# A change to a kernel

A Trainium2 kernel in raw Bass. Each change is traced through the code before it is run; then its result is given, and at the end why.

## The inputs

From the reference program:

~~~python
kernel_name = 'mk_conv_seq_d1_conv_nhwc192_r2_188ace'
~~~

The reference program's inputs, by name, type and shape:

~~~text
x: float32 [8, 64, 64, 96]
L0_conv_u_w: float32 [288, 96]
L0_conv_u_b: float32 [288]
L0_conv_v_w: float32 [288, 96]
L0_conv_v_b: float32 [288]
L0_conv_o_w: float32 [96, 288]
L0_conv_o_b: float32 [96]
L0_conv_rpe1_pos_w: float32 [256, 1]
L0_conv_rpe1_pos_b: float32 [256]
L0_conv_rpe1_lw: float32 [3, 256, 256]
L0_conv_rpe1_lb: float32 [3, 256]
L0_conv_rpe1_out_w: float32 [288, 256]
L0_conv_rpe1_out_b: float32 [288]
L0_conv_rpe2_pos_w: float32 [256, 1]
L0_conv_rpe2_pos_b: float32 [256]
L0_conv_rpe2_lw: float32 [3, 256, 256]
L0_conv_rpe2_lb: float32 [3, 256]
L0_conv_rpe2_out_w: float32 [288, 256]
L0_conv_rpe2_out_b: float32 [288]
~~~

## The kernel

This version passes the check below. Parts that the changes do not touch are left out, as marked.

~~~python
import concourse.bass as bass
from concourse import mybir
from contextlib import ExitStack
IMAGES, HEIGHT, WIDTH, E = 8, 64, 64, 96
D = 288
RPE, LAYERS = 256, 3
EPS = 1e-8
TINY = 1e-30
P = 128
NB = 4
STEPS = HEIGHT // 2
HALVES = IMAGES // NB
ALL_STEPS = HALVES * STEPS
KE = E + 1
NCH = D // E
GROUP = 32
GROUPS = D // GROUP
UNIT = 8
GU = GROUP // UNIT
UNITS = D // UNIT
HALF_UNITS = 2 * UNITS
RC = RPE // P
TOK = NB * P
CH = 4
NORMS = (CH, 2)
ROOT_GUESS = 0x1FBD1DF5
LAG_V, LAG_O = 2, 3
def tno_kernel(nc, x, u_wT, u_b, v_wT, v_b, o_wT, o_b, pos_w, pos_b, lwT, lb, out_wT, out_b, out):
    f32, f32r, i32 = mybir.dt.float32, mybir.dt.float32r, mybir.dt.int32
    ALU, ACT, AX = mybir.AluOpType, mybir.ActivationFunctionType, mybir.AxisListType
    ctx = ExitStack()
    with ctx:
        base = -(-nc.sbuf_base // 32) * 32
        def place(name, shape, offset, dtype=f32):
            return nc.alloc_sbuf_tensor_at(name, shape, dtype, offset=base + offset)
        V_BYTES = STEPS * D * NB * 4
        v = place("v", [P, STEPS, D, NB], 0)
        w_raw = place("w_raw", [KE, 2, D], 0)
        x_all = place("x_all", [P, STEPS, NB, E], V_BYTES - STEPS * NB * E * 4)
# ... lines 40 to 56 stand in the diff
        r_ow = place("r_ow", [P, 2, RC, D], R)
        r_pos = place("r_pos", [P, P], R + 4608)
        r_ones = place("r_ones", [P, P], R + 5120)
        r_h = place("r_h", [P, 2, RC, P], R + 5632)
        r_sq = place("r_sq", [P, 2, RC, P], R + 7680)
        r_in = place("r_in", [P, 2, RC, P], R + 9728)
        r_diag = place("r_diag", [P, 2, P], R + 11776)
        r_a = place("r_a", [P, 2, D], R + 12800)
        r_ob = place("r_ob", [1, 2, D], R + 15104)
# ... lines 66 to 79 stand in the diff
        U_BANK = [0, 1, 2]
        Y_BANK = [4, 5, 3]
        X_BANK, O_BANK = 6, 7
        v_dram = nc.dram_tensor("v_dram", (HALVES, STEPS, P, D * NB), f32, kind="Internal").ap()
        y_dram = nc.dram_tensor("y_dram", (HALVES, STEPS, P, D * NB), f32, kind="Internal").ap()
        a_dram = nc.dram_tensor("a_dram", (2, UNITS, P, UNIT), f32, kind="Internal").ap()
        def by_column(dram, half):
            return dram[half].rearrange("t (q k w) m -> k (t q) w m", q=2, k=2)
        def sem(name):
            return ctx.enter_context(nc.semaphore(name))
        x_all_loaded = sem("x_all_loaded")
        weights_loaded, wo_loaded, rpe_loaded = sem("weights_loaded"), sem("wo_loaded"), sem("rpe_loaded")
        zeroed, consts_ready, positions = sem("zeroed"), sem("consts_ready"), sem("positions")
        dve_chain, norm_chain = sem("dve_chain"), sem("norm_chain")
        rpe_squared, rpe_summed, rpe_diag = sem("rpe_squared"), sem("rpe_summed"), sem("rpe_diag")
        rpe_spread, rpe_normed, rpe_layer = sem("rpe_spread"), sem("rpe_normed"), sem("rpe_layer")
        a_ready, a_stored = sem("a_ready"), sem("a_stored")
        xn_loaded, squared, norms_summed, norms_ready = (
            sem("xn_loaded"), sem("squared"), sem("norms_summed"), sem("norms_ready"))
        xa_loaded = [sem(f"xa_loaded{k}") for k in range(2)]
        xb_loaded = [sem(f"xb_loaded{k}") for k in range(CH)]
        x_scaled, x_transposed, xh_ready, xl_ready = (
            sem("x_scaled"), sem("x_transposed"), sem("xh_ready"), sem("xl_ready"))
        x_projected = sem("x_projected")
        rows_set = sem("rows_set")
        v_first = sem("v_first")
        v_ready, v_stored = sem("v_ready"), sem("v_stored")
        u_part, u_ready = sem("u_part"), sem("u_ready")
        ysum_loaded = [sem(f"ysum_loaded{k}") for k in range(2)]
        ysum_ready, y_transposed, g_ready = sem("ysum_ready"), sem("y_transposed"), sem("g_ready")
        o_projected, o_ready = sem("o_projected"), sem("o_ready")
        o_stored = [sem(f"o_stored{k}") for k in range(CH)]
# ... lines 112 to 118 stand in the diff
            engine.wait_ge(semaphore, count)
        def xs_a(half, t):
# ... lines 121 to 141 stand in the diff
            def load_x_all(c):
                wait(sp, x_all_loaded, 16 * c)
                sp.dma_start(x_all[:, CH * c:CH * (c + 1)].rearrange("p s n e -> p s (n e)"),
# ... lines 145 to 148 left out
            sp.dma_start(w_raw[0:E, 0], v_wT).then_inc(weights_loaded, 16)
            sp.dma_start(w_raw[E:KE, 0], v_b).then_inc(weights_loaded, 16)
            sp.dma_start(w_raw[0:E, 1], u_wT).then_inc(weights_loaded, 16)
            sp.dma_start(w_raw[E:KE, 1], u_b).then_inc(weights_loaded, 16)
            load_x_all(1)
            sp.dma_start(r_lb[:], lb).then_inc(rpe_loaded, 16)
# ... lines 155 to 162 left out
            sp.dma_start(wo[E:KE, 0, 0:E], o_b).then_inc(wo_loaded, 16)
            def store_a():
                sp.wait_ge(a_ready, 2)
                for n in range(2):
                    sp.dma_start(a_dram[n].rearrange("u k c -> k u c"),
                                 r_a[:, n].rearrange("p (u c) -> p u c", c=UNIT)).then_inc(a_stored, 16)
            def load_a(t, r):
                sp.wait_ge(x_transposed, xs_a(1, t) - 3)
                sp.dma_start(x_a[:, r % 2].rearrange("p n e -> p (n e)"),
                             x[bass.ds(STEPS + t, 1)].rearrange("s p m -> p (s m)")).then_inc(xa_loaded[r % 2], 16)
            def load_norms(j):
                wait(sp, norms_summed, STEPS // NORMS[0] + j)
                sp.dma_start(x_n[:].rearrange("p (s n) e -> p s (n e)", n=NB),
                             x[bass.ds(STEPS + NORMS[1] * j, NORMS[1])].rearrange("s p m -> p s m")
                             ).then_inc(xn_loaded, 16)
            def store_v(half, t):
# ... lines 179 to 214 stand in the diff
                def store_yh(group, slot, n):
                    sp.wait_ge(conv_out, HALF_UNITS * half + n)
# ... lines 217 to 255 stand in the diff
                                load_norms(2 * c + (r // 2 + 1))
                            if not first or r >= LAG_V:
                                store_v(1, CH * c + (r - LAG_V))
                        if not first or r >= LAG_O:
# ... lines 260 to 268 stand in the diff
            phase_c(1)
            phase_b(1, False)
            for r in range(CH):
                sp.wait_ge(o_stored[r], 16 * HALVES * STEPS // CH)
        @block.gpsimd
        def _(pool):
            nc.gpsimd.memset(ident[:], 0.0).then_inc(zeroed, 1)
# ... lines 276 to 283 left out
            def scale(half, t, source, target):
                factor = rn[:, bass.ds((STEPS * half + t) * NB, NB)].unsqueeze(2).to_broadcast([P, NB, E])
                nc.gpsimd.tensor_tensor(out=target, in0=source, in1=factor, op=ALU.mult).then_inc(x_scaled, 1)
# ... lines 287 to 294 left out
            def square(source, target):
                nc.gpsimd.tensor_tensor(out=target, in0=source, in1=source, op=ALU.mult).then_inc(squared, 1)
            def square_a0(c, r):
                if r == 0:
                    pool.wait_ge(x_all_loaded, 16 * (c + 1))
                    wait(pool, norms_summed, c)
                square(x_all[:, bass.ds(CH * c + r, 1)].rearrange("p s n e -> p (s n) e"),
                       x_sq[:, NB * r:NB * (r + 1)])
            def square_a1(j):
                pool.wait_ge(xn_loaded, 16 * (j + 1))
                square(x_n[:], x_n[:])
            def scale_b(half, t, c, r):
                back = xs_b(half, t) - (3 if half == 0 else 1)
# ... lines 308 to 332 stand in the diff
                        pool.wait_ge(ysum_loaded[r % 2], 16 * (STEPS // 2) * half + 32 * c + (16 * (r // 2) + 16))
                        nc.gpsimd.tensor_tensor(out=ysum[:, r % 2].rearrange("p c n -> p (c n)"),
                                                in0=ysum[:, r % 2].rearrange("p c n -> p (c n)"),
                                                in1=v[:, bass.ds(t, 1)].rearrange("p s c n -> p (s c n)"),
                                                op=ALU.add).then_inc(ysum_ready, 1)
                        if with_a:
                            if r % 2 == 0 and not (last and r == CH - 2):
                                square_a1(2 * c + (r // 2 + 1))
                            scale_a1(t, c, r)
                        if r < CH - 1:
                            scale_b(half, t + 1, c, r + 1)
                        elif not last:
# ... lines 345 to 351 stand in the diff
        @block.scalar
        def _(act):
            def high(xs, r):
                act.wait_ge(x_transposed, xs + 1)
                wait(act, x_projected, xs - 1)
                nc.scalar.copy(xh[0:E, r % 2], ps[0:E, X_BANK]).then_inc(xh_ready, 1)
            def silu_v(half, t, xs):
                for q in range(2):
# ... lines 360 to 363 left out
                    else:
                        act.wait_ge(x_projected, xs + 1)
# ... lines 366 to 369 left out
            def silu_u(half, t, xs):
                for k in range(NCH):
                    if k < NCH - 1:
                        act.wait_ge(u_part, (NCH - 1) * (STEPS * half + t) + (k + 1))
                    else:
                        act.wait_ge(x_projected, xs + 1)
                    wait(act, g_ready, NCH * (STEPS * half + t) - (NCH - 1 - k))
                    nc.scalar.activation(ut[:, k], ps[0:E, U_BANK[k]], ACT.Silu).then_inc(u_ready, 1)
            high(xs_a(0, 0), 0)
            def phase_a(c, first, last):
                for r in range(CH):
                    t = CH * c + r
                    if not (last and r == CH - 1):
                        high(xs_a(0, t + 1), r + 1)
                    silu_v(0, t, xs_a(0, t))
            chunks(act, phase_a)
            def phase_c(half):
                def evacuate(n, u, target):
                    act.wait_ge(conv_done, HALF_UNITS * half + n + 1)
                    nc.scalar.copy(target, ps[:, 2 * u:2 * u + 2].rearrange(
                        "p k (c t n) -> p t (k c) n", c=NB, t=STEPS)).then_inc(conv_out, 1)
                def rows(group, n):
                    for u in range(GU):
# ... lines 393 to 397 left out
            def phase_b(half, with_a):
                high(xs_b(half, 0), 0)
                def body(c, first, last):
                    for r in range(CH):
                        t = CH * c + r
                        more = not (last and r == CH - 1)
                        if with_a:
                            high(xs_a(1, t), 1)
                            silu_u(half, t, xs_b(half, t))
                            if more:
                                high(xs_b(half, t + 1), 0)
                            silu_v(1, t, xs_a(1, t))
                        else:
                            if more:
                                high(xs_b(half, t + 1), r + 1)
                            silu_u(half, t, xs_b(half, t))
                chunks(act, body)
# ... lines 415 to 419 left out
        def _(dve):
            links = [0]
            def link(instruction):
# ... lines 423 to 459 stand in the diff
                            small[k]().then_inc(norm_chain, 1)
# ... lines 461 to 500 stand in the diff
            for n in range(2):
                for c in range(RC):
# ... lines 503 to 518 stand in the diff
                    dve.wait_ge(stage_loaded[u], count)
# ... lines 520 to 526 stand in the diff
                def rows(group, n):
                    for u in range(GU):
                        pair(u, n + u, loads(n))
                def columns(group, slot, n):
                    for u in range(GU):
# ... lines 532 to 540 stand in the diff
                        t = CH * c + r
                        m = STEPS * half + t
                        more = not (last and r == CH - 1)
                        if with_a:
                            low(xs_a(1, t), 1)
                        elif more:
                            low(xs_b(half, t + 1), r + 1)
                        wait(dve, o_projected, m - 1)
                        for k in range(NCH):
                            dve.wait_ge(u_ready, NCH * m + (k + 1))
                            dve.wait_ge(y_transposed, NCH * m + (k + 1))
                            nc.vector.tensor_tensor(out=g[0:E, r % 2, k], in0=ps[0:E, Y_BANK[k]], in1=ut[:, k],
                                                    op=ALU.mult).then_inc(g_ready, 1)
                        if not first or r > 0:
                            add_x(m - 1, (r - 1) % CH)
                        if with_a:
                            if more:
                                low(xs_b(half, t + 1), 0)
                            if not (last and r >= CH - 2):
                                j = 2 * c + (r // 2 + 1)
                                norms(((0, 1), (2,))[r % 2], STEPS + 2 * j, NORMS[1], x_n[:], STEPS // NORMS[0] + j)
                chunks(dve, body)
                add_x(STEPS * half + STEPS - 1, CH - 1)
            def add_x(m, r):
                dve.wait_ge(o_projected, m + 1)
                nc.vector.tensor_tensor(out=x_b[:, r], in0=ps[:, O_BANK].rearrange("p (n e) -> p n e", n=NB)[:, :, 0:E],
                                        in1=x_b[:, r], op=ALU.add).then_inc(o_ready, 1)
# ... lines 568 to 573 left out
        def _(pe):
            def rpe_part(layer, r):
                if r == 0:
# ... lines 577 to 579 left out
                    pe.wait_ge(rpe_squared, layer + 1)
                    for n in range(2):
                        for c in range(RC):
# ... lines 583 to 595 stand in the diff
                            for o in range(RC):
                                for c in range(RC):
                                    last = nc.tensor.matmul(ps[:, 5, (RC * n + o) * P:(RC * n + o + 1) * P],
# ... lines 599 to 605 left out
                    last.then_inc(rpe_layer, 1)
            def transpose_x(xs, tile):
                pe.wait_ge(x_scaled, xs + 1)
                wait(pe, xl_ready, xs)
                for n in range(NB):
                    last = nc.tensor.transpose(ps[0:E, X_BANK, n * P:(n + 1) * P], tile[:, n], ident[:])
                last.then_inc(x_transposed, 1)
# ... lines 613 to 627 left out
            def project_u(half, t, xs, r):
                pe.wait_ge(xl_ready, xs + 1)
                wait(pe, u_ready, NCH * (STEPS * half + t))
                if half == 0:
                    pe.wait_ge(v_ready, 2 * STEPS + 2 * t)
                for k in range(NCH):
                    for s, (xp, wp) in enumerate(SPLIT):
                        last = nc.tensor.matmul(ps[0:E, U_BANK[k]], wu[:, wp, k * E:(k + 1) * E], (xh, xl)[xp][:, r % 2],
                                                start=(s == 0), stop=(s == len(SPLIT) - 1))
                    last.then_inc(u_part if k < NCH - 1 else x_projected, 1)
# ... lines 638 to 648 left out
            def project_out(m, r):
                pe.wait_ge(g_ready, NCH * (m + 1))
                wait(pe, o_ready, m)
# ... lines 652 to 656 left out
                last.then_inc(o_projected, 1)
            pe.wait_ge(consts_ready, 1)
            pe.wait_ge(rows_set, 2)
            transpose_x(xs_a(0, 0), x_a0[:, 0])
            def phase_a(c, first, last):
                for r in range(CH):
                    t = CH * c + r
                    if not (last and r == CH - 1):
                        transpose_x(xs_a(0, t + 1), x_a0[:, (r + 1) % CH])
# ... lines 666 to 677 stand in the diff
                    for j in range(UNIT):
                        last = nc.tensor.matmul(ps[:, 2 * u + j // NB, (j % NB) * P:(j % NB + 1) * P],
                                                toep[:, u, j], operand(j), start=True, stop=True)
# ... lines 681 to 686 stand in the diff
                    pe.wait_ge(vh_loaded[slot], 32 * loads * half + 16 * (group - slot) + 32)
                    for u in range(GU):
                        unit(n + u, u, lambda j: vh[:, slot, :, u * UNIT + j, :])
                groups(pe, rows, columns)
# ... lines 691 to 698 stand in the diff
                        m = STEPS * half + t
                        more = not (last and r == CH - 1)
                        transpose_y(half, t, r)
# ... lines 702 to 714 stand in the diff
            phase_c(0)
            phase_b(0, True)
            phase_c(1)
# ... lines 718 to 747 left out
~~~

## The check

Each version is built for the chip and then run in the instruction-level simulator with its race detector on. The run must end, and the outputs must be finite and agree with the reference within bounds. A version can fail by a data race, a semaphore race, a deadlock, NaN or inf, wrong values, a read of memory that it has not written, or a refusal by the build. The simulator fills memory that was never written with NaN and refuses most reads of bytes that still belong to an earlier tile.

## Change 1, to the kernel above

~~~diff
--- before.py
+++ after.py
@@ -40,17 +40,17 @@
         HB = STEPS * GROUP * NB * 4
         vh = place("vh", [P, 2, STEPS, GROUP, NB], V_BYTES)
         toep = place("toep", [P, GU, UNIT, P], V_BYTES + 2 * HB)
-        stage = place("stage", [P, 2, 64 * UNIT], V_BYTES + 2 * HB + 16384)
+        stage = [place(f"stage{k}", [P, 64 * UNIT], V_BYTES + 2 * HB + 18432 - 2048 * k) for k in range(2)]
         region_end = V_BYTES + 2 * HB + 16384 + 4096
-        g = place("g", [KE, 2, NCH, TOK], V_BYTES)
-        xh = place("xh", [KE, 2, TOK], V_BYTES + 12288, f32r)
-        xl = place("xl", [KE, 2, TOK], V_BYTES + 16384, f32r)
-        xn_b = place("xn_b", [P, 2, NB, E], V_BYTES + 20480)
-        x_a = place("x_a", [P, 2, NB, E], V_BYTES + 23552)
+        ysum = place("ysum", [P, 2, D, NB], V_BYTES)
+        x_a = place("x_a", [P, 2, NB, E], V_BYTES + 12288)
+        xh = place("xh", [KE, 2, TOK], V_BYTES + 18432, f32r)
+        xl = place("xl", [KE, 2, TOK], V_BYTES + 22528, f32r)
         x_b = place("x_b", [P, CH, NB, E], V_BYTES + 26624)
-        ut = place("ut", [E, NCH, TOK], V_BYTES + 32768)
-        ysum = place("ysum", [P, 2, D, NB], V_BYTES + 38912)
-        x_a0 = place("x_a0", [P, CH, NB, E], V_BYTES + 20480)
+        g = place("g", [KE, 2, NCH, TOK], V_BYTES + 32768)
+        ut = place("ut", [E, NCH, TOK], V_BYTES + 45056)
+        xn_b = [place("xn_b0", [P, NB, E], V_BYTES + 16384), place("xn_b1", [P, NB, E], V_BYTES + 51200)]
+        x_a0 = place("x_a0", [P, CH, NB, E], V_BYTES + 12288)
         x_sq = place("x_sq", [P, CH * NB, E], V_BYTES + 26624)
         r_lw = place("r_lw", [P, 2, LAYERS, RC, RPE], V_BYTES)
         R = V_BYTES + 32768
@@ -66,14 +66,13 @@
         r_posi = place("r_posi", [P, P], R + 17408, i32)
         r_pw = place("r_pw", [P, 2, 2, RC], R + 17920)
         r_lb = place("r_lb", [P, 2, LAYERS, RC], R + 17952)
-        r_tmp = place("r_tmp", [P, 4, 2], R + 18016)
         wv = place("wv", [KE, 2, D], region_end, f32r)
         wu = place("wu", [KE, 2, D], region_end + 2304, f32r)
         wo = place("wo", [KE, NCH, P], region_end + 4608)
         ident = place("ident", [P, P], region_end + 6144)
         rn = place("rn", [P, ALL_STEPS * NB], region_end + 6656)
         x_n = place("x_n", [P, NORMS[1] * NB, E], region_end + 7680)
-        n_tmp = place("n_tmp", [P, 4, CH * NB], region_end + 10752)
+        n_tmp = place("n_tmp", [P, 3, CH * NB + 2], region_end + 10752)
         assert base + region_end + 11008 <= nc.sbuf_usable_end
         ps = ctx.enter_context(nc.psum_tensor("ps", [P, 8, 512], f32))
         V_BANK = [0, 2]
@@ -112,7 +111,8 @@
         stage_loaded = [sem(f"stage_loaded{k}") for k in range(GU)]
         toep_zeroed, toep_ready = sem("toep_zeroed"), sem("toep_ready")
         vh_loaded = [sem(f"vh_loaded{k}") for k in range(2)]
-        conv_done, conv_out, yh_stored = sem("conv_done"), sem("conv_out"), sem("yh_stored")
+        conv_done, conv_out = sem("conv_done"), sem("conv_out")
+        yh_stored = [sem(f"yh_stored{k}") for k in range(2)]
         def wait(engine, semaphore, count):
             if isinstance(count, int) and count <= 0:
                 return
@@ -121,21 +121,30 @@
             return t if half == 0 else STEPS + 1 + 2 * t
         def xs_b(half, t):
             return STEPS + 2 * t if half == 0 else 3 * STEPS + t
-        def chunks(engine, body, alone=1, after=None):
+        def chunks(engine, body, alone=1, after=None, tail=1):
             for c in range(alone):
                 body(c, c == 0, False)
             if after:
                 after()
-            with engine.Fori(alone, STEPS // CH - 1) as c:
+            with engine.Fori(alone, STEPS // CH - tail) as c:
                 body(c, False, False)
-            body(STEPS // CH - 1, False, True)
+            for c in range(STEPS // CH - tail, STEPS // CH):
+                body(c, False, c == STEPS // CH - 1)
+        def row_unit(group):
+            return GU + 2 * GU * (group - 1)
+        def column_unit(group):
+            return 2 * GU + 2 * GU * group
         def groups(engine, row_block, column_block):
             row_block(0, 0)
-            with engine.Fori(0, (GROUPS - 1) // 2) as i:
+            with engine.Fori(0, (GROUPS - 3) // 2) as i:
                 for k in range(2):
                     row_block(2 * i + (k + 1), GU + 2 * GU * (2 * i + k))
                     column_block(2 * i + k, k, 2 * GU + 2 * GU * (2 * i + k))
-            column_block(GROUPS - 1, (GROUPS - 1) % 2, GU + 2 * GU * (GROUPS - 1))
+            row_block(GROUPS - 2, row_unit(GROUPS - 2))
+            column_block(GROUPS - 3, 0, column_unit(GROUPS - 3))
+            column_block(GROUPS - 2, 1, column_unit(GROUPS - 3) + GU)
+            row_block(GROUPS - 1, column_unit(GROUPS - 3) + 2 * GU)
+            column_block(GROUPS - 1, 0, column_unit(GROUPS - 3) + 3 * GU)
         block = ctx.enter_context(nc.Block())
         @block.sync
         def _(sp):
@@ -179,36 +188,39 @@
                 sp.wait_ge(v_ready, 2 * (STEPS * half + t) + 2)
                 sp.dma_start(v_dram[half, bass.ds(t, 1)].rearrange("s p m -> p (s m)"),
                              v[:, bass.ds(t, 1)].rearrange("p s c n -> p (s c n)")).then_inc(v_stored, 16)
-            def load_b(half, t, r, first):
-                if half or not first:
-                    sp.wait_ge(o_stored[r], 16 * (STEPS // CH) * half + t * 4 - 4 * r)
+            def load_xb(half, t, r):
                 sp.dma_start(x_b[:, r].rearrange("p n e -> p (n e)"),
                              x[bass.ds(STEPS * half + t, 1)].rearrange("s p m -> p (s m)")).then_inc(xb_loaded[r], 16)
-                wait(sp, y_transposed, NCH * (STEPS * half + t - 1))
+            def load_ysum(half, t, r):
                 sp.dma_start(ysum[:, r % 2].rearrange("p c n -> p (c n)"),
                              y_dram[half, bass.ds(t, 1)].rearrange("s p m -> p (s m)")).then_inc(ysum_loaded[r % 2], 16)
             def store_out(half, t, r):
                 sp.wait_ge(o_ready, STEPS * half + t + 1)
                 sp.dma_start(out[bass.ds(STEPS * half + t, 1)].rearrange("s p m -> p (s m)"),
                              x_b[:, r].rearrange("p n e -> p (n e)")).then_inc(o_stored[r], 16)
+            def load_toep(half, axis, unit, u, n):
+                e = u % 2
+                wait(sp, toep_ready, 2 * (HALF_UNITS * half + n - GU) + 2)
+                src = a_dram[axis, bass.ds(unit, 1)].rearrange("u k c -> (u k) c")[0:1]
+                runs = bass.AP(src.tensor, src.offset, [[UNIT, 64], [1, 64 * UNIT]])
+                sp.dma_start(stage[u // 2][64 * e:64 * e + 64], runs).then_inc(stage_loaded[u], 16)
+            def toeps(half, axis, group, n, units=range(GU)):
+                for u in units:
+                    load_toep(half, axis, group * GU + u, u, n + u)
+            def after_networks():
+                store_a()
+                sp.wait_ge(a_stored, 32)
+                toeps(0, 0, 0, 0)
             def phase_a(c, first, last):
                 for r in range(CH):
                     store_v(0, CH * c + r)
-            chunks(sp, phase_a, LAYERS + 1, store_a)
+            chunks(sp, phase_a, LAYERS + 2, after_networks)
             load_norms(0)
             def phase_c(half):
-                sp.wait_ge(a_stored, 32)
-                for k in range(CH if half else 0):
-                    sp.wait_ge(o_stored[k], 16 * (STEPS // CH) * half)
-                wait(sp, x_projected, (STEPS * 3) * half)
-                def load_toep(axis, unit, u, n):
-                    e = u % 2
-                    wait(sp, toep_ready, 2 * (HALF_UNITS * half + n - GU) + 2)
-                    src = a_dram[axis, bass.ds(unit, 1)].rearrange("u k c -> (u k) c")[0:1]
-                    runs = bass.AP(src.tensor, src.offset, [[UNIT, 64], [1, 64 * UNIT]])
-                    sp.dma_start(stage[64 * e:64 * e + 64, u // 2], runs).then_inc(stage_loaded[u], 16)
                 def load_vh(group, slot):
                     for k in range(2):
+                        if not (isinstance(group, int) and group < 2):
+                            sp.wait_ge(yh_stored[k], 16 * GROUPS * half + 16 * (group - 1))
                         sp.dma_start(vh[64 * k:64 * k + 64, slot].rearrange("p w c n -> p w (c n)"),
                                      by_column(v_dram, half)[k][:, :, bass.ds(group * (GROUP * NB), GROUP * NB)]
                                      ).then_inc(vh_loaded[slot], 16)
@@ -217,39 +229,55 @@
                     for k in range(2):
                         sp.dma_start(by_column(y_dram, half)[k][:, :, bass.ds(group * (GROUP * NB), GROUP * NB)],
                                      vh[64 * k:64 * k + 64, slot].rearrange("p w c n -> p w (c n)")
-                                     ).then_inc(yh_stored, 16)
-                def toeps(axis, group, n):
-                    for u in range(GU):
-                        load_toep(axis, group * GU + u, u, n + u)
-                toeps(0, 0, 0)
+                                     ).then_inc(yh_stored[k], 16)
+                def all_stored(count):
+                    for k in range(2):
+                        sp.wait_ge(yh_stored[k], 16 * (GROUPS * half + count))
+                toeps(half, 0, 1, GU)
                 sp.wait_ge(v_stored, 16 * STEPS * (half + 1))
+                if half:
+                    for k in range(CH):
+                        sp.wait_ge(o_stored[k], 16 * (STEPS // CH))
+                    sp.wait_ge(x_projected, STEPS * 3)
                 load_vh(0, 0)
-                toeps(0, 1, GU)
                 load_vh(1, 1)
-                toeps(1, 0, 2 * GU)
-                toeps(0, 2, 3 * GU)
-                done = 2 * GROUPS * 16 * half
-                def later(group, slot, last=False):
+                toeps(half, 1, 0, 2 * GU)
+                toeps(half, 0, 2, 3 * GU)
+                def later(group, slot):
                     n = GU + 2 * GU * (group - 1)
-                    toeps(1, group - 1, n + GU)
+                    toeps(half, 1, group - 1, n + GU)
                     store_yh(group - 2, slot, n)
-                    if not last:
-                        toeps(0, group + 1, n + 2 * GU)
-                    sp.wait_ge(yh_stored, done + 32 * (group - 1))
+                    toeps(half, 0, group + 1, n + 2 * GU)
                     load_vh(group, slot)
-                with sp.Fori(0, (GROUPS - 3) // 2) as i:
+                with sp.Fori(0, (GROUPS - 5) // 2) as i:
                     for k in range(2):
                         later(2 * i + (2 + k), k)
-                later(GROUPS - 1, (GROUPS - 1) % 2, True)
-                toeps(1, GROUPS - 1, GU + 2 * GU * (GROUPS - 1))
-                store_yh(GROUPS - 2, (GROUPS - 2) % 2, GU + 2 * GU * (GROUPS - 1))
-                store_yh(GROUPS - 1, (GROUPS - 1) % 2, HALF_UNITS)
-                sp.wait_ge(yh_stored, done + 32 * GROUPS)
+                later(GROUPS - 3, 0)
+                n = row_unit(GROUPS - 2)
+                toeps(half, 1, GROUPS - 3, n + GU)
+                store_yh(GROUPS - 4, 1, n)
+                toeps(half, 1, GROUPS - 2, n + 2 * GU)
+                load_vh(GROUPS - 2, 1)
+                toeps(half, 0, GROUPS - 1, n + 3 * GU)
+                store_yh(GROUPS - 3, 0, n + 2 * GU)
+                toeps(half, 1, GROUPS - 1, n + 4 * GU)
+                load_vh(GROUPS - 1, 0)
+                store_yh(GROUPS - 2, 1, n + 3 * GU)
+                all_stored(GROUPS - 1)
+                for r in range(CH):
+                    load_xb(half, r, r)
+                store_yh(GROUPS - 1, 0, HALF_UNITS)
+                all_stored(GROUPS)
             def phase_b(half, with_a):
                 def body(c, first, last):
                     for r in range(CH):
                         t = CH * c + r
-                        load_b(half, t, r, first)
+                        if not first:
+                            sp.wait_ge(o_stored[r], 16 * (STEPS // CH) * half + 16 * c)
+                            load_xb(half, t, r)
+                        if not first or r >= 2:
+                            sp.wait_ge(y_transposed, NCH * (STEPS * half + t - 1))
+                        load_ysum(half, t, r)
                         if with_a:
                             load_a(t, r)
                             if r % 2 == 0 and not (last and r == CH - 2):
@@ -260,9 +288,14 @@
                             store_out(half, CH * c + (r - LAG_O), (r - LAG_O) % CH)
                 chunks(sp, body)
                 if with_a:
-                    for t in range(STEPS - LAG_V, STEPS):
-                        store_v(1, t)
-                for t in range(STEPS - LAG_O, STEPS):
+                    store_v(1, STEPS - 2)
+                    sp.wait_ge(x_transposed, xs_b(0, STEPS - 1) + 1)
+                    toeps(1, 0, 0, 0, range(2))
+                    store_out(half, STEPS - 3, (STEPS - 3) % CH)
+                    sp.wait_ge(g_ready, NCH * STEPS)
+                    toeps(1, 0, 0, 0, range(2, GU))
+                    store_v(1, STEPS - 1)
+                for t in range(STEPS - LAG_O + with_a, STEPS):
                     store_out(half, t, t % CH)
             phase_c(0)
             phase_b(0, True)
@@ -308,25 +341,40 @@
                 if not (isinstance(t, int) and t < 2):
                     pool.wait_ge(x_transposed, back)
                 pool.wait_ge(xb_loaded[r], 16 * (STEPS // CH) * half + 16 * c + 16)
-                scale(half, t, x_b[:, r], xn_b[:, r % 2])
-            for r in range(CH):
-                square_a0(0, r)
+                scale(half, t, x_b[:, r], xn_b[r % 2][:])
+            for c in range(2):
+                for r in range(CH):
+                    square_a0(c, r)
             def phase_a(c, first, last):
                 for r in range(CH):
                     scale_a0(CH * c + r, c, r)
-                    if not last:
-                        square_a0(c + 1, r)
-            chunks(pool, phase_a)
+                    if not (isinstance(c, int) and c >= STEPS // CH - 2):
+                        for k in ((), (0,), (1,), (2, 3))[r]:
+                            square_a0(c + 2, k)
+            chunks(pool, phase_a, tail=2)
+            def zero_toep(half):
+                for u in range(GU):
+                    for k in range(2):
+                        nc.gpsimd.memset(toep[64 * k:64 * k + 64, u, :, 64 - 64 * k:P - 64 * k], 0.0).then_inc(toep_zeroed, 1)
+                        pool.wait_ge(toep_zeroed, 2 * GU * half + 2 * u + k + 1)
+            pool.wait_ge(a_stored, 32)
+            pool.wait_ge(x_scaled, STEPS)
+            zero_toep(0)
             square_a1(0)
-            def zero_toep(half):
+            def phase_b(half, with_a):
                 for k in range(2):
-                    nc.gpsimd.memset(toep[64 * k:64 * k + 64, :, :, 64 - 64 * k:P - 64 * k], 0.0).then_inc(toep_zeroed, 1)
-                    pool.wait_ge(toep_zeroed, 2 * half + k + 1)
-            pool.wait_ge(a_stored, 32)
-            pool.wait_ge(squared, CH * (STEPS // CH) + 1)
-            zero_toep(0)
-            def phase_b(half, with_a):
+                    pool.wait_ge(yh_stored[k], 16 * (GROUPS * half + GROUPS - 1))
+                if half == 0:
+                    pool.wait_ge(squared, CH * (STEPS // CH) + 1)
+                nc.gpsimd.memset(xh[E:KE].bitcast(f32), 1.0).then_inc(rows_set, 1)
+                pool.wait_ge(rows_set, 3 * half + 3)
+                nc.gpsimd.memset(xl[E:KE].bitcast(f32), 0.0).then_inc(rows_set, 1)
+                pool.wait_ge(rows_set, 3 * half + 4)
                 scale_b(half, 0, 0, 0)
+                pool.wait_ge(x_scaled, xs_b(half, 0) + 1)
+                pool.wait_ge(conv_done, HALF_UNITS * (half + 1))
+                nc.gpsimd.memset(g[E:KE, :, 0], 1.0).then_inc(rows_set, 1)
+                pool.wait_ge(rows_set, 3 * half + 5)
                 def body(c, first, last):
                     for r in range(CH):
                         t = CH * c + r
@@ -345,7 +393,7 @@
                             scale_b(half, t + 1, c + 1, 0)
                 chunks(pool, body)
             phase_b(0, True)
-            pool.wait_ge(g_ready, NCH * STEPS)
+            pool.wait_ge(o_projected, STEPS)
             pool.wait_ge(x_scaled, 3 * STEPS)
             zero_toep(1)
             phase_b(1, False)
@@ -423,37 +471,35 @@
                 links[0] += 1
                 instruction.then_inc(dve_chain, 1)
                 dve.wait_ge(dve_chain, links[0])
-            def inverse(target, total, root, inv, source, scale):
-                ts = nc.vector.tensor_scalar
-                steps = [lambda: ts(total, source, scale, None, ALU.mult),
-                         lambda: ts(root.bitcast(i32), total.bitcast(i32), 1, None, ALU.logical_shift_right),
-                         lambda: ts(root.bitcast(i32), root.bitcast(i32), float(ROOT_GUESS), None, ALU.add),
-                         lambda: ts(root, root, 2.0, None, ALU.mult),
-                         lambda: ts(total, total, 2.0, None, ALU.mult)]
+            def inverse(total, root, inv):
+                ts, stt = nc.vector.tensor_scalar, nc.vector.scalar_tensor_tensor
+                steps = [lambda: ts(root.bitcast(i32), total.bitcast(i32), 1, None, ALU.logical_shift_right),
+                         lambda: ts(root.bitcast(i32), root.bitcast(i32), float(ROOT_GUESS), None, ALU.add)]
                 for _ in range(3):
                     steps += [lambda: nc.vector.reciprocal(inv, root),
-                              lambda: nc.vector.tensor_tensor(out=inv, in0=inv, in1=total, op=ALU.mult),
-                              lambda: nc.vector.scalar_tensor_tensor(out=root, in0=root, scalar=0.5, in1=inv,
-                                                                     op0=ALU.mult, op1=ALU.add)]
-                return steps + [lambda: ts(root, root, 0.5, EPS, ALU.mult, ALU.add),
-                                lambda: nc.vector.reciprocal(target, root)]
+                              lambda: stt(out=inv, in0=inv, scalar=0.5, in1=total, op0=ALU.mult, op1=ALU.mult),
+                              lambda: stt(out=root, in0=root, scalar=0.5, in1=inv, op0=ALU.mult, op1=ALU.add)]
+                return steps + [lambda: ts(root, root, EPS, None, ALU.add)]
             dve.wait_ge(weights_loaded, 4 * 16)
             for n, w in enumerate((wv, wu)):
                 link(nc.vector.tensor_copy(w[:, 0], w_raw[:, n]))
                 link(nc.vector.tensor_tensor(out=w[:, 1], in0=w_raw[:, n], in1=w[:, 0].bitcast(f32), op=ALU.subtract))
-            def bias_rows():
-                nc.vector.memset(xh[E:KE].bitcast(f32), 1.0).then_inc(rows_set, 1)
-                nc.vector.memset(xl[E:KE].bitcast(f32), 0.0).then_inc(rows_set, 1)
-            def norms(parts, first_step, steps, x2, batch):
+            def norms(parts, first_step, steps, x2, batch, layer=None):
                 cols = steps * NB
-                total, root, inv = (n_tmp[:, k, 0:cols] for k in range(3))
-                small = inverse(rn[:, bass.ds(first_step * NB, cols)], total, root, inv, total, 1.0 / E)
+                wide = cols if layer is None else cols + 2
+                total, root, inv = (n_tmp[:, k, 0:wide] for k in range(3))
+                small = [lambda: nc.vector.tensor_scalar(total[:, 0:cols], total[:, 0:cols], 1.0 / E, None, ALU.mult)]
+                small += inverse(total, root, inv)
+                small += [lambda: nc.vector.reciprocal(rn[:, bass.ds(first_step * NB, cols)], root[:, 0:cols])]
                 for part in parts:
                     if part == 0:
                         dve.wait_ge(squared, CH * (batch + 1) if steps == CH else batch + (CH - 1) * (STEPS // CH) + 1)
-                        nc.vector.reduce_sum(total, x2, axis=AX.X).then_inc(norms_summed, 1)
+                        nc.vector.reduce_sum(total[:, 0:cols], x2, axis=AX.X).then_inc(norms_summed, 1)
                         dve.wait_ge(norms_summed, batch + 1)
                         continue
+                    if part == 1 and layer is not None:
+                        dve.wait_ge(rpe_summed, layer + 1)
+                        nc.vector.tensor_scalar(total[:, cols:wide], ps[:, 7, 0:2 * P:P], 1.0 / RPE, None, ALU.mult)
                     half_way = len(small) // 2
                     for k in range(half_way * (part - 1), half_way * part):
                         if k < len(small) - 1:
@@ -461,40 +507,38 @@
                             dve.wait_ge(norm_chain, (len(small) - 1) * batch + (k + 1))
                         else:
                             small[k]().then_inc(norms_ready, 1)
-            def rpe_part(layer, r):
-                if r == 0:
-                    nc.vector.tensor_tensor(out=r_sq[:], in0=r_h[:], in1=r_h[:], op=ALU.mult).then_inc(rpe_squared, 1)
-                elif r == 1:
-                    dve.wait_ge(rpe_summed, layer + 1)
-                    for step in inverse(r_tmp[:, 3], r_tmp[:, 0], r_tmp[:, 1], r_tmp[:, 2],
-                                        ps[:, 7, 0:2 * P:P], 1.0 / RPE):
-                        link(step())
-                    for n in range(2):
-                        nc.vector.tensor_scalar(r_diag[:, n], ident[:], r_tmp[:, 3, n:n + 1], None,
-                                                ALU.mult).then_inc(rpe_diag, 1)
-                elif r == 2:
-                    dve.wait_ge(rpe_spread, layer + 1)
-                    for c in range(RC):
-                        nc.vector.scalar_tensor_tensor(out=r_in[:, :, c], in0=r_h[:, :, c], scalar=0.0,
-                                                       in1=ps[:, 4, 0:2 * P].rearrange("p (n k) -> p n k", n=2),
-                                                       op0=ALU.max, op1=ALU.mult).then_inc(rpe_normed, 1)
-                else:
-                    dve.wait_ge(rpe_layer, layer + 1)
-                    for n in range(2):
-                        if layer == LAYERS:
-                            nc.vector.tensor_copy(r_a[:, n], ps[:, 4 + n, 0:D]).then_inc(a_ready, 1)
-                        else:
-                            for c in range(RC):
-                                last = nc.vector.tensor_scalar(
-                                    r_h[:, n, c], ps[:, 5, (RC * n + c) * P:(RC * n + c + 1) * P],
-                                    r_lb[:, n, layer, c:c + 1], None, ALU.add)
-                    if layer < LAYERS:
-                        link(last)
+                    if part == 2 and layer is not None:
+                        link(nc.vector.reciprocal(inv[:, cols:wide], root[:, cols:wide]))
+                        for n in range(2):
+                            nc.vector.tensor_scalar(r_diag[:, n], ident[:], inv[:, cols + n:cols + n + 1], None,
+                                                    ALU.mult).then_inc(rpe_diag, 1)
+            def rpe_square():
+                nc.vector.tensor_tensor(out=r_sq[:], in0=r_h[:], in1=r_h[:], op=ALU.mult).then_inc(rpe_squared, 1)
+            def rpe_norm(layer):
+                dve.wait_ge(rpe_spread, layer + 1)
+                for c in range(RC):
+                    nc.vector.scalar_tensor_tensor(out=r_in[:, :, c], in0=r_h[:, :, c], scalar=0.0,
+                                                   in1=ps[:, 4, 0:2 * P].rearrange("p (n k) -> p n k", n=2),
+                                                   op0=ALU.max, op1=ALU.mult).then_inc(rpe_normed, 1)
+            def rpe_finish(layer):
+                dve.wait_ge(rpe_layer, layer + 1)
+                for n in range(2):
+                    if layer == LAYERS:
+                        nc.vector.tensor_copy(r_a[:, n], ps[:, 4 + n, 0:D]).then_inc(a_ready, 1)
+                    else:
+                        for c in range(RC):
+                            last = nc.vector.tensor_scalar(
+                                r_h[:, n, c], ps[:, 5, (RC * n + c) * P:(RC * n + c + 1) * P],
+                                r_lb[:, n, layer, c:c + 1], None, ALU.add)
+                if layer < LAYERS:
+                    link(last)
+                    rpe_square()
             def low(xs, r):
                 dve.wait_ge(xh_ready, xs + 1)
                 nc.vector.tensor_tensor(out=xl[0:E, r % 2], in0=ps[0:E, X_BANK], in1=xh[0:E, r % 2].bitcast(f32),
                                         op=ALU.subtract).then_inc(xl_ready, 1)
-            bias_rows()
+            nc.vector.memset(xh[E:KE].bitcast(f32), 1.0).then_inc(rows_set, 1)
+            nc.vector.memset(xl[E:KE].bitcast(f32), 0.0).then_inc(rows_set, 1)
             norms((0, 1, 2), 0, CH, x_sq[:], 0)
             dve.wait_ge(rpe_loaded, 9 * 16)
             dve.wait_ge(positions, 2)
@@ -503,16 +547,20 @@
                     last = nc.vector.tensor_scalar(r_h[:, n, c], r_pos[:], r_pw[:, 0, n, c:c + 1],
                                                    r_pw[:, 1, n, c:c + 1], ALU.mult, ALU.add)
             link(last)
+            rpe_square()
             low(xs_a(0, 0), 0)
             def phase_a(c, first, last):
+                networks = isinstance(c, int) and c <= LAYERS
                 for r in range(CH):
                     if not (last and r == CH - 1):
                         low(xs_a(0, CH * c + (r + 1)), r + 1)
                     if not last:
-                        norms(((0,), (1,), (2,), ())[r], CH * (c + 1), CH, x_sq[:], c + 1)
-                    if isinstance(c, int) and c <= LAYERS:
-                        rpe_part(c, r)
-            chunks(dve, phase_a, LAYERS + 1)
+                        norms(((0,), (1,), (2,), ())[r], CH * (c + 1), CH, x_sq[:], c + 1, c if networks else None)
+                    if networks and r == CH - 1:
+                        rpe_norm(c)
+                    if isinstance(c, int) and 0 < c <= LAYERS + 1 and r == 0:
+                        rpe_finish(c - 1)
+            chunks(dve, phase_a, LAYERS + 2)
             def phase_c(half):
                 def pair(u, n, count):
                     e = u % 2
@@ -520,7 +568,7 @@
                     wait(dve, conv_done, HALF_UNITS * half + n - GU + 1)
                     for k in range(2):
                         nc.vector.tensor_copy(toep[64 * k:64 * k + 64, u, :, 64 * k:64 * k + 64],
-                                              stage[64 * e:64 * e + 64, u // 2].rearrange("p (i c) -> p c i", c=UNIT)[:, :, ::-1]
+                                              stage[u // 2][64 * e:64 * e + 64].rearrange("p (i c) -> p c i", c=UNIT)[:, :, ::-1]
                                               ).then_inc(toep_ready, 1)
                 def loads(n):
                     return 16 * (2 * GROUPS * half) + (16 // GU) * n + 16
@@ -532,9 +580,6 @@
                         pair(u, n + u, loads(n))
                 groups(dve, rows, columns)
             def phase_b(half, with_a):
-                dve.wait_ge(yh_stored, 32 * GROUPS * (half + 1))
-                bias_rows()
-                nc.vector.memset(g[E:KE, :, 0], 1.0).then_inc(rows_set, 1)
                 low(xs_b(half, 0), 0)
                 def body(c, first, last):
                     for r in range(CH):
@@ -583,13 +628,13 @@
                             last = nc.tensor.matmul(ps[:, 7, n * P:(n + 1) * P], r_sq[:, n, c], r_ones[:],
                                                     start=(c == 0), stop=(c == RC - 1))
                     last.then_inc(rpe_summed, 1)
-                elif r == 1:
+                elif r == 2:
                     pe.wait_ge(rpe_diag, 2 * (layer + 1))
                     for n in range(2):
                         last = nc.tensor.matmul(ps[:, 4, n * P:(n + 1) * P], r_ones[:], r_diag[:, n],
                                                 start=True, stop=True)
                     last.then_inc(rpe_spread, 1)
-                elif r == 2:
+                elif r == 3:
                     pe.wait_ge(rpe_normed, RC * (layer + 1))
                     for n in range(2):
                         if layer < LAYERS:
@@ -666,12 +711,9 @@
                     project_v(0, t, xs_a(0, t), r)
                     if isinstance(c, int) and c <= LAYERS:
                         rpe_part(c, r)
-            chunks(pe, phase_a, LAYERS + 1)
+            chunks(pe, phase_a, LAYERS + 2)
             def phase_c(half):
                 pe.wait_ge(v_ready, 2 * STEPS * (half + 1))
-                if half:
-                    pe.wait_ge(o_ready, STEPS)
-                pe.wait_ge(toep_zeroed, 2 * (half + 1))
                 def unit(n, u, operand):
                     pe.wait_ge(toep_ready, 2 * (HALF_UNITS * half) + 2 * n + 2)
                     wait(pe, conv_out, HALF_UNITS * half + n - GU + 1)
@@ -681,6 +723,10 @@
                     last.then_inc(conv_done, 1)
                 def rows(group, n):
                     for u in range(GU):
+                        if isinstance(group, int) and group == 0:
+                            pe.wait_ge(toep_zeroed, 2 * GU * half + 2 * u + 2)
+                            if half and u == GU - 1:
+                                pe.wait_ge(o_ready, STEPS)
                         unit(n + u, u, lambda j: v[:, :, bass.ds(group * GROUP + (u * UNIT + j), 1), :])
                 def columns(group, slot, n):
                     loads = -(-GROUPS // 2) if slot == 0 else GROUPS // 2
@@ -691,8 +737,10 @@
             def phase_b(half, with_a):
                 pe.wait_ge(wo_loaded, 2 * 16)
                 pe.wait_ge(conv_out, HALF_UNITS * (half + 1))
-                pe.wait_ge(rows_set, 2 + 3 * (half + 1))
-                transpose_x(xs_b(half, 0), xn_b[:, 0])
+                transpose_x(xs_b(half, 0), xn_b[0])
+                pe.wait_ge(rows_set, 3 * half + 4)
+                project_u(half, 0, xs_b(half, 0), 0)
+                pe.wait_ge(rows_set, 3 * half + 5)
                 def body(c, first, last):
                     for r in range(CH):
                         t = CH * c + r
@@ -702,13 +750,14 @@
                         if with_a:
                             transpose_x(xs_a(1, t), x_a[:, r % 2])
                         elif more:
-                            transpose_x(xs_b(half, t + 1), xn_b[:, (r + 1) % 2])
-                        project_u(half, t, xs_b(half, t), 0 if with_a else r)
+                            transpose_x(xs_b(half, t + 1), xn_b[(r + 1) % 2])
+                        if not (first and r == 0):
+                            project_u(half, t, xs_b(half, t), 0 if with_a else r)
                         if not first or r > 0:
                             project_out(m - 1, r - 1)
                         if with_a:
                             if more:
-                                transpose_x(xs_b(half, t + 1), xn_b[:, (r + 1) % 2])
+                                transpose_x(xs_b(half, t + 1), xn_b[(r + 1) % 2])
                             project_v(1, t, xs_a(1, t), 1)
                 chunks(pe, body)
                 project_out(STEPS * half + STEPS - 1, CH - 1)
~~~

### Trace

**Step 1. The diff in order.**
- Layout: `stage` becomes two tiles; `g, xh, xl, xn_b, x_a, ut, ysum, x_a0` move; `r_tmp` goes; `n_tmp` is [P,3,18].
- `yh_stored` becomes a pair.
- `chunks` gains `tail`; `groups` ends rows 7, columns 6 and 7, row 8, column 8.
- SP: `load_b` splits, first stage loads move into phases A and B, the phase C tail is reordered, `x_b` loads early.
- Pool: squares run two chunks ahead; `zero_toep` goes per unit; bias rows move here from DVE.
- DVE: the network's root joins `norms`, 14 operations instead of 16; network parts shift by a step.
- PE: network parts at r = 0, 2, 3; per-unit zero wait; the first `project_u` is hoisted.

**Step 2. Byte map, offsets from V_BYTES.** HB = 16384.
- vh slot 0 is 0..16384 and slot 1 is 16384..32768. toep is 32768..49152, stage1 49152..51200, stage0 51200..53248.
- Phase B: ysum 0..9216, x_a 12288..15360, xn_b0 16384..17920, xh 18432..22528, xl ..26624, x_b ..32768, g ..45056, ut ..51200, xn_b1 51200..52736. These are disjoint from each other.
- Phase A: r_lw 0..12288, x_a0 12288..18432, x_sq 26624..32768, also disjoint.
- `n_tmp` takes 216 bytes of its 256, so the limit assertion is unaffected.

**Step 3. Network root.** Is every column ready when read? `small` has 1 + 2 + 9 + 1 + 1 = 14 entries, halves of 7, and 13 chain counts per batch, which matches `(len(small) - 1) * batch`. Columns 16..17 of `total` are written by an uncounted `tensor_scalar`; the next instruction `small[0]` increments `norm_chain` and is waited. The Trainium skill's TensorE page calls the VectorE queue strict FIFO, so that wait covers the earlier write. Newton: inv = 0.5·total/root, then root = 0.5·root + inv, the square-root step; EPS is added and the reciprocal is linked before `r_diag` reads it. The values agree with the old doubled form.

**Step 4. Phase A handshakes, chunk c.** PE r=0 runs transpose(4c+1), project, then waits `rpe_squared` c+1. DVE r=0 runs low(4c+1), then `rpe_finish(c-1)`, which squares; chunk 0's square precedes `low`. DVE r=1 waits `rpe_summed`. PE r=2 waits `rpe_diag` after its transpose(4c+3), which `low` at DVE r=2 needs first, so there is no cycle. DVE r=3 waits `rpe_spread`, PE r=3 waits `rpe_normed`, and DVE chunk c+1 waits `rpe_layer`. Layer 3 finishes in chunk 4, which is static since `LAYERS + 2` = 5.

**Step 5. Squares two ahead.** Chunk c, r=1: `scale_a0`, then square (c+2, 0), waiting `norms_summed` c+2. DVE supplies it at r=0 after low(4c+1), which needs the scale of 4c+1, issued just before. The prologue's chunk 1 waits for batch 0's sum. The loop is c = 1..5, and the last square is chunk 7 at c=5; c = 6, 7 skip. This closes.

**Step 6. Early stage loads, half 0.** stage1 covers R+16384..18432, thus the end of r_ob, r_posi, r_pw and r_lb. Could a reader remain? The loads follow `a_stored` 32, after `a_ready`, after the last `rpe_layer`. No reader remains. `zero_toep(0)` also waits `a_stored`, so r_ow through r_a are dead.

**Step 7. Unit numbers.** Row 0 n=0; the loop gives rows 1..6 at 4..44 and columns 0..5 at 8..48. Then row 7 n=52, column 6 n=56, column 7 n=60, row 8 n=64, column 8 n=68, ending at 71. SP's loads go 0, 4, 8, 12; `later(2)` 16, 20; ... `later(6)` 48, 52; then 56, 60, 64, 68: the same order. Stage counts `4n+16` match, 18 loads per u per half.

**Step 8. vh reuse and deadlock.** `store_yh(5,1,52)` waits conv_out 52, and column 5 ended at 51. load_vh(7) waits six stores (0..5); load_vh(8) waits seven. Ahead of load_vh(7), toeps at 60 need pair 59, thus conv_done 56, row 7, which needs no new vh. Toeps at 64 need conv_done 60, column 6, with vh group 6 loaded by `later(6)`. Toeps at 68 need column 7, loaded already. Each later store is issued after the wait it could satisfy, so no foreign increment meets it. `vh_loaded[0]` for group 6 is 128, four loads of 32.

**Step 9. Into phase B.** Pool waits eight stores per k before writing xh and xl rows and xn_b0, all in slot 1, whose last group 7 is stored. Store 8 is issued only after `all_stored(8)`. SP's `load_xb` fits slot 1 too; ysum and x_a in slot 0 follow `all_stored(9)`. The g row follows conv_done 72·(half+1). Rows counts: DVE 2, pool 3, 4, 5, then 6, 7, 8; PE waits 4, 5 and 7, 8.

Removed DVE wait on `yh_stored`: does `low` write xl over live vh? Its chain is pool `x_scaled`, PE transpose, ACT `xh_ready`, DVE, so pool's wait orders it. ut is written after `project_u`, which follows `conv_out` all on PE. xn_b1 over stage0: pool has waited all conv_done.

**Step 10. Phase B loops.** t=4: `o_stored[0]` waits 16·(8·half+1); store of step 0 was issued at t=3. Last t=31: step 27 was stored at t=30. The ysum wait 3(m−1) frees step m−2. The hoisted `project_u` uses banks 0..2, after `conv_out`; the body skips it only for first, r=0.

**Step 11. Turn to half 1.** stage0 loads after `x_transposed` 95 = xs_b(0,31)+1, so xn_b1's last read is done; stage1 loads after `g_ready` 96, so ut is dead. `zero_toep(1)` waits `o_projected` 32, so PE has read g. DVE's own toep writes follow add_x(31), which waits the same count. PE units 0..2 take banks 0..5: `v_ready` 128 and `g_ready` 96 cover the readers. Unit 3 takes banks 6 and 7, behind `o_ready` 32 for bank 7, while `xl_ready`, waited by the last projection, frees bank 6. This is the PSUM bank rule's demand. load_vh(0) waits every `o_stored` and x_projected 96.

ACT's row evacuation lines are left out, so whether they wait for `v_stored` is not visible; the old half-0 order already issued stage loads before SP's `v_stored` wait.

SP's final stores: 29 inside the turn, then 30 and 31; half 1 runs 29..31.

**Step 12. Weighing.** No fault was found. The riskiest new access is the early stage0/stage1 load for half 1 over xn_b1 and ut, closed by `sp.wait_ge(x_transposed, xs_b(0, STEPS - 1) + 1)` and `sp.wait_ge(g_ready, NCH * STEPS)`. The residual doubt is the unseen ACT lines. The forecast is a pass.

Verdict before the run: it passes the check (chance of passing: 86 in 100).

### Result

The version failed with a data race.

~~~text
RaceCondition: Single-core race (core 0)
WRITE(v_49) without proper synchronization with prior op READ(v_49) that updates v_stored to 336, but this WRITE only waited on v_stored >= 320. The prior op is SDMA packets on HWDGE queue of SP (qSPDynamicHW) engines 0,1,2,3,4,5,6,7,8,9,10,11,12,13,14,15 (#49 on engine 0).
Prior Instruction I-191 :  SP DMACopy out=[dt.float32@v_dram_set:R[SP_tmp_183][[1152, 128], [1, 1152]], R64[SP_bcreg1_lo:SP_bcreg1_hi]] in=[dt.float32@v_49_set:R[SP_tmp_189][[36864, 128], [1, 1152]], R64[SP_bcreg1_lo:SP_bcreg1_hi]] queue=qSPDynamicHW mode=Copy oob_is_err=True cce_op=AluOpType.bypass single_packet=False ant_dge_precooked=True  update:S[v_stored]+=16
Current Instruction I-2414 : ACT TensorCopy wait:S[conv_done]>=1 out=[dt.float32@v_49_set:[[36864, 128], [1152, 32], [1, 32]]] in=[dt.float32@ps_set:[[4096, 128], [4, 32], [128, 8], [1, 4]]]  update:S[conv_out]++1
~~~

## Trying a fix

ACT's first row evacuation, behind `conv_done>=1`, writes 32 columns of every step of `v` while the store of step 20, which raises `v_stored` to 336, may still read it. No ACT wait on `v_stored` is printed, and likely none is left out. Ring order did the work: on one queue of one DMA engine, a later descriptor's completion follows an earlier one's read, and unit 0's stage load used to come after all 32 stores. `toeps(0, 0, 0, 0)` in `after_networks` now follows 5 chunks, 20 stores, hence 320. SP's own wait for 512 does not reach ACT. Half 1 has the slip too: `toeps(1, 0, 0, 0, range(2))` and its partner precede `store_v(1, STEPS - 1)`. A repair must order each half's first evacuation after all its stores. One ACT wait per half does so and keeps the early loads.

~~~diff
--- before.py
+++ after.py
@@ -433,4 +433,5 @@
             chunks(act, phase_a)
             def phase_c(half):
+                act.wait_ge(v_stored, 16 * STEPS * (half + 1))
                 def evacuate(n, u, target):
                     act.wait_ge(conv_done, HALF_UNITS * half + n + 1)
~~~

ACT runs its evacuations in order, so waits for 512 and 1024 put every write of `v` after all the stores of its half. No cycle should arise: those stores need `v_ready`, which ACT has raised before phase C, and SP's waits ahead of them need only earlier phases. Half 1 increments follow ACT's first wait. The remaining risk is another lost ring order or a left-out line that this race hid. Chance of passing: 83 in 100.

The patched version passed the check.

The run confirms that the missing order was ACT's write after the stores; no chip ran the patched version. The added wait cures the fault in half 0. The 1024 for half 1 is argued from the code, since no run tested it alone. "32 columns of every step" is wrong: a unit writes 32 elements of each step, 8 columns by 4 images. The claim about "every write of `v`" holds of the evacuations alone, since each store follows the write that raised `v_ready`. "likely none is left out" guesses at hidden ACT lines; the message shows only that none of them orders this write after a count above 320.

## Why change 1 failed

The Trainium skill's DMA page gives the rule: on one queue of one DMA engine, a later descriptor's completion means that an earlier one has finished reading. A DMA queued after that descriptor is not covered by its completion and must be ordered before the write in another way, most plainly by a wait on its own full completion count.

PE's `v_ready` wait shows only that `v` was written. A second path protected the old order: `zero_toep(0)` waited for `squared` 33, hence for `load_norms(0)`, also queued after the stores. On the chip too, row-convolved data could reach `v_dram`.

The trace in hindsight. Step 11 failed. It left `v_stored` as something not visible and excused it with "the old half-0 order already issued stage loads before SP's `v_stored` wait". That is true, but it compares the loads with SP's wait, where their place among the stores decides.

Step 6 visited the move and asked only about dead network buffers, not what the early conv unit lets ACT overwrite. `evacuate` is printed with a single wait, on `conv_done`. Tracing back from its first count through `toep_ready`, `stage_loaded`, `toep_zeroed` and `v_ready` meets no store after the twentieth.

Step 6 also named only the `a_stored` wait of `zero_toep(0)` and passed over what its dropped wait for `squared` 33 had carried. For the turn to half 1, step 11 checked the stage bytes and PSUM banks but not `store_v(1, STEPS - 1)`, which the patched version's wait also covers. Step 12 then named the stage loads over `xn_b1` and `ut` as the riskiest new access, while the access that raced was ACT's write of `v`. The byte map of step 2, the norm counts of step 3 and the unit numbers of step 7 recount correctly.

To carry over. When a load is moved ahead of other DMAs on its queue, trace what its semaphore finally releases, and check that every DMA still reading the bytes then overwritten is ordered before the write, most plainly by a wait for its own full completion count.
